# A change to a kernel

A Trainium2 kernel in raw Bass. Each change is traced through the code before it is run; then its result is given, and at the end why.

## The inputs

The reference program's inputs, by name, type and shape:

~~~text
x: float32 [16, 256, 512]
ctx_1024: float32 [16, 256, 256]
mask_BxS2_bf1: bool [16, 256]
L0_xattn_Wq: float32 [512, 2048]
L0_xattn_Wk: float32 [256, 1024]
L0_xattn_Wv: float32 [256, 1024]
L0_xattn_Wo: float32 [2048, 512]
L0_ffn_gate_w: float32 [32, 512]
L0_ffn_gate_bias: float32 [32]
L0_ffn_w1: float32 [32, 512, 256]
L0_ffn_w2: float32 [32, 256, 512]
L0_ffn_w3: float32 [32, 512, 256]
L0_ffn_shared_gate: float32 [512, 512]
L0_ffn_shared_up: float32 [512, 512]
L0_ffn_shared_down: float32 [512, 512]
~~~

## The kernel

This version passes the check below. Parts that the changes do not touch are left out, as marked.

~~~python
from contextlib import ExitStack
from itertools import groupby
import numpy as np
import concourse.bass as bass
import concourse.mybir as mybir
F32, F16, U32, U8 = mybir.dt.float32, mybir.dt.float16, mybir.dt.uint32, mybir.dt.uint8
ALU = mybir.AluOpType
ACT = mybir.ActivationFunctionType
AX = mybir.AxisListType
P = 128
B, T, D = 16, 256, 512
S, DC = 256, 256
HEADS, KV, HD = 16, 8, 128
PAIR = HEADS // KV
E, TOPK, GROUPS, TOPG = 32, 4, 4, 2
F, FS = 256, 512
ROUTE_SCALE = 2.0
CAP = 2 * (2 * 256 * TOPK // E)
N = B * T
EPG = E // GROUPS
TB, SB, KD, KC, FB, FSB = T // P, S // P, D // P, DC // P, F // P, FS // P
TURNS = B * KV
CELLS = PAIR * TB
assert CAP == P
W_S = 64.0
X_S = 64.0
# ... lines 27 to 33 left out
SCORE_SCALE = 1.0 / float(np.sqrt(np.float32(HD)))
# ... lines 35 to 54 left out
class Split:
    def __init__(self, hi, lo):
        self.hi, self.lo = hi, lo
    def __getitem__(self, at):
        return Split(self.hi[at], self.lo[at])
# ... lines 60 to 67 left out
def build(nc, x, ctx_t, mask, mask_cols, wq, wk, wv, wo, gate_t, gate_bias, w1, w2, w3,
          shared_gate, shared_up, shared_down, out):
    stack = ExitStack()
    with stack:
        def sbuf(name, shape, dt=F32):
            return stack.enter_context(nc.sbuf_tensor(name, [P] + list(shape), dt))
        def split(name, shape):
            both = sbuf(name, [2] + list(shape), F16)
            if len(shape) == 1:
                return Split(both[:, 0, :], both[:, 1, :])
            return Split(both[:, 0], both[:, 1])
        def signal(name):
            return stack.enter_context(nc.semaphore(name))
# ... lines 81 to 83 left out
        x2t_kept = nc.dram_tensor("x2t_kept", (3, P, 2 * KD * T), F16, kind="Internal").ap()
        slot_table = nc.dram_tensor("slot_table", (CAP * E, 2), U32, kind="Internal").ap()
        sizes = [(KC, KV * HD), (KC, KV * HD), (KD, HEADS * HD), (HEADS, D), (SB, KV * HD), (SB, KV * HD),
                 (CELLS, S), (CELLS, S), (CELLS, S)]
        arena = sbuf("arena", [sum(2 * k * n for k, n in sizes)], F16)
        def carve():
            at = 0
            for k, n in sizes[:-3]:
                yield Split(*(arena[:, at + i * k * n:at + (i + 1) * k * n].rearrange("p (k n) -> p k n", k=k)
# ... lines 93 to 97 left out
        wv_s, wk_s, wq_s, wo_s, v_s0, v_s1, probs_at, p_rows_at, p_both_at = carve()
        v_s = [v_s0, v_s1]
# ... lines 100 to 104 left out
        x_in = [sbuf(f"x_in{n}", [TB, D]) for n in range(2)]
        xn_half = sbuf("xn_half", [TB, 2, D], F16)
        xn_both = [sbuf(f"xn_both{n}", [2, KD, T], F16) for n in range(2)]
        xn_t = [Split(both[:, 0], both[:, 1]) for both in xn_both]
        ctx_in = sbuf("ctx_in", [KC, S])
        ctx_both = [sbuf(f"ctx_both{n}", [2, KC, S], F16) for n in range(2)]
        ctx_s = [Split(both[:, 0], both[:, 1]) for both in ctx_both]
        mask_in = sbuf("mask_in", [S], U8)
        mask_add = [sbuf(f"mask_add{n}", [S]) for n in range(2)]
        mask_cols_in = sbuf("mask_cols_in", [B * SB], U8)
        value_scale = sbuf("value_scale", [B * SB])
        q_t = split("q_t", [PAIR * T])
        k_both = sbuf("k_both", [2, S], F16)
        k_t = Split(k_both[:, 0, :], k_both[:, 1, :])
        probs = probs_at.bitcast(F32).rearrange("p (c s) -> p c s", c=CELLS)
        neg_max = sbuf("neg_max", [CELLS])
# ... lines 121 to 129 stand in the diff
        var_eps = [sbuf(f"var_eps{n}", [TB]) for n in range(2)]
        rstd = [sbuf(f"rstd{n}", [TB]) for n in range(2)]
        minus_half = sbuf("minus_half", [TB])
        x1 = sbuf("x1", [TB, D])
        xn2_half = sbuf("xn2_half", [TB, 2, D], F16)
        xn2_both = sbuf("xn2_both", [2, KD, T], F16)
        xn2_t = Split(xn2_both[:, 0], xn2_both[:, 1])
        spare = weight_in[0][:, :].rearrange("p (n t d) -> p n t d", n=2, t=TB)
        xn2_full = spare[:, 1]
        def xn_full(b):
            return x1[:, :, :] if b < 2 else spare[:, 0]
        tanh_g = sbuf("tanh_g", [T])
        gated = sbuf("gated", [T])
        hidden = sbuf("hidden", [T])
        h_t = split("h_t", [FSB, T])
        bias_row = sbuf("bias_row", [E])
# ... lines 146 to 176 left out
        expert_w = [Split(arena[:, 2 * n * EW:(2 * n + 1) * EW], arena[:, (2 * n + 1) * EW:(2 * n + 2) * EW])
# ... lines 178 to 181 left out
        rows_t = [Split(both[:, 0], both[:, 1]) for both in rows_both]
# ... lines 183 to 187 left out
        expert_h_t = [Split(*(half[:, n * FB * P:(n + 1) * FB * P].rearrange("p (f c) -> p f c", f=FB)
# ... lines 189 to 196 left out
            return x2t_place[LATE.index(z)] if z in LATE[:4] else xn2_both[:, :, :, :]
        def late_x2t(n):
            return Split(x2t_place[n % 4][:, 0], x2t_place[n % 4][:, 1])
        late_hidden = [hidden, mask_add[0]]
        late_h_t = [h_t, Split(*(both[:, :, :, :].rearrange("p h k s -> p (h k s)").rearrange("p (f t) -> p f t", f=FSB)
                                 for both in ctx_both))]
        shared_y = [[weight_in[0][:, (2 * n + t) * D:(2 * n + t + 1) * D] for t in range(TB)] for n in range(2)]
        ps_score = [bank("ps_score0"), bank("ps_score1")]
        ps_fill = [bank("ps_fill0"), bank("ps_fill1")]
        ps_head = bank("ps_head")
        ps_query = bank("ps_query")
        ps_out = [bank("ps_out0"), bank("ps_out1")]
        ps_last = [ps[:, :].bitcast(F16) for ps in ps_score]
        ps_rows = ps_fill[1][:, :].bitcast(F16)
        ps_piece = [ps_fill[0], ps_query]
        consts = signal("consts")
        in_x = [signal(f"in_x{n}") for n in range(2)]
        in_ctx, in_mask, in_const, out_blank = (signal(n) for n in ("in_ctx", "in_mask", "in_const", "out_blank"))
        in_weight = [signal(f"in_weight{n}") for n in range(2)]
        turned, xt_turned, x2t_turned, out_rows, out_xn2, in_table = (signal(n) for n in ("turned", "xt_turned", "x2t_turned", "out_rows", "out_xn2", "in_table"))
        scattered = [signal(f"scattered{n}") for n in range(2)]
        gathered = [signal(f"gathered{n}") for n in range(3)]
        in_expert = [signal(f"in_expert{n}") for n in range(AHEAD)]
        out_x2t = signal("out_x2t")
        in_x2t = [signal(f"in_x2t{n}") for n in range(3)]
        added_first, added = signal("added_first"), signal("added")
        pe_key, pe_query, pe_value, pe_score, pe_head, pe_out = (
            signal(n) for n in ("pe_key", "pe_query", "pe_value", "pe_score", "pe_head", "pe_out"))
        pe_x2t, pe_gate, pe_rank, pe_up, pe_down = (
            signal(n) for n in ("pe_x2t", "pe_gate", "pe_rank", "pe_up", "pe_down"))
        pe_rows, pe_eup, pe_eht, pe_ey = (signal(n) for n in ("pe_rows", "pe_eup", "pe_eht", "pe_ey"))
        weight_hi, xn_hi, key_hi, query_hi, value_hi, head_hi, xn2_hi, ctx_hi, norm_hi = (
            signal(n) for n in ("weight_hi", "xn_hi", "key_hi", "query_hi", "value_hi", "head_hi", "xn2_hi", "ctx_hi",
                                "norm_hi"))
        glu_hi, eht_hi = signal("glu_hi"), signal("eht_hi")
        expert_hi = [signal(f"expert_hi{n}") for n in range(3)]
        weight_lo, xn_lo, key_lo, query_lo, value_lo, head_lo, xn2_lo, ctx_lo, norm_lo = (
            signal(n) for n in ("weight_lo", "xn_lo", "key_lo", "query_lo", "value_lo", "head_lo", "xn2_lo", "ctx_lo",
# ... lines 235 to 242 stand in the diff
            signal(n) for n in ("gate_exp", "used", "weighed", "placed", "slotted"))
        ident_halved, last_copied, rows_copied = (signal(n) for n in ("ident_halved", "last_copied", "rows_copied"))
        tanhed, hid, shared_done, staged = (signal(n) for n in ("tanhed", "hid", "shared_done", "staged"))
        table_scaled, etanhed, ehid, scaled_y = (signal(n) for n in ("table_scaled", "etanhed", "ehid", "scaled_y"))
        dve_own, pool_own = signal("dve_own"), signal("pool_own")
        CONSTS = 13
        def rows_of(w):
            return w.rearrange("(k p) n -> p k n", p=P)
        jobs = [("wk", wk_s, rows_of(wk), KC, KV * HD),
                (("wq", 0), wq_s[:, :, 0:512], rows_of(wq)[:, :, 0:512], KD, 512),
                ("wv", wv_s, rows_of(wv), KC, KV * HD)]
        for c in range(4):
            at = slice(c * 512, (c + 1) * 512)
            if c:
                jobs.append((("wq", c), wq_s[:, :, at], rows_of(wq)[:, :, at], KD, 512))
            jobs.append((("wo", c), wo_s[:, 4 * c:4 * c + 4, :], rows_of(wo)[:, 4 * c:4 * c + 4, :], 4, D))
# ... lines 259 to 277 left out
        def second(b, j):
            a, z = b + 1, b - 1
            if b == 0:
                tiles = [(b_, half, s) for b_ in (0, 1) for half in range(2) for s in range(SB)][SB:]
# ... lines 282 to 287 left out
        before = {}
        for bank_no, first_use in ((0, [("value", 0, 0, 1)]), (1, [("key", 0), ("value", 0, 0, 0)])):
            held = list(first_use)
            for i in range(TURNS):
# ... lines 292 to 295 left out
                if bank_no == 1 and i + 1 < TURNS:
# ... lines 297 to 333 left out
        def sync_program(sp):
# ... lines 335 to 340 left out
            def load_x(b):
                if b >= 2:
                    sp.wait_ge(x1_done, TB * (b - 1))
                sp.dma_start(x_in[b % 2][:, :, :], x[b * T:(b + 1) * T, :].rearrange("(t p) d -> p t d", p=P)).then_inc(
# ... lines 345 to 350 left out
            def load_mask(b):
                if b:
                    sp.wait_ge(masked, b)
                sp.dma_start(mask_in[:, :], mask[b:b + 1, :].broadcast_to([P, S])).then_inc(in_mask, 16)
            def store_rows(z, t):
# ... lines 356 to 359 left out
                r = z * T + t * P
                sp.dma_start(out[r:r + P, :], x1[:, t, :]).then_inc(out_rows, 16)
            def store_xn2(z):
                sp.wait_ge(xn2_lo, TB * (z + 1))
                sp.dma_start(xn2_rows[z * T:(z + 1) * T, :].rearrange("(t p) d -> p t d", p=P),
                             xn2_half[:, :, :, :].rearrange("p t h d -> p t (h d)")).then_inc(out_xn2, 16)
            def turn_xn(b, t):
# ... lines 367 to 369 left out
                sp.dma_start_transpose(xn_both[b % 2][:, :, :, t * P:(t + 1) * P].rearrange("p h k c -> p (h k) c"),
                                       xn_half[:, t, :, :].rearrange("p h d -> p (h d)")).then_inc(xt_turned, 16)
            def turn_xn2(z, t):
                if z > DEFER + 2:
                    sp.wait_ge(pe_gate, z)
                    sp.wait_ge(out_x2t, 16 * (z - DEFER - 2))
                elif z:
                    sp.wait_ge(pe_up, FSB * min(z, DEFER))
                if z == DEFER:
                    sp.wait_ge(weight_lo, split_rows[-1])
                sp.wait_ge(xn2_lo, TB * z + t + 1)
                sp.dma_start_transpose(x2t_both(z)[:, :, :, t * P:(t + 1) * P].rearrange("p h k c -> p (h k) c"),
                                       xn2_half[:, t, :, :].rearrange("p h d -> p (h d)")).then_inc(x2t_turned, 16)
            def keep_x2t(z):
                sp.wait_ge(x2t_turned, 16 * TB * (z + 1))
                sp.dma_start(x2t_kept[z - LATE[4]], xn2_both[:, :, :, :].rearrange("p h k t -> p (h k t)")).then_inc(
                    out_x2t, 16)
            def load_x2t(n):
                sp.wait_ge(out_x2t, 48)
                sp.wait_ge(pe_up, ups(n - 4, FSB))
# ... lines 390 to 402 stand in the diff
                    sp.wait_ge(pe_query, TURNS)
                    if over_wo(e):
                        sp.wait_ge(pe_out, TURNS)
                else:
                    sp.wait_ge(expert_lo[2], e - AHEAD + 1)
                sig = in_expert[e % AHEAD]
                for n, part in enumerate((w1, w3)):
                    sp.dma_start(w[:, n * THIRD:(n + 1) * THIRD], part[e].rearrange("(p k) n -> p (k n)", p=P)).then_inc(
                        sig, 16)
                sp.dma_start(w[:, 2 * THIRD:], w2[e].rearrange("(p k) n -> p (k n)", p=P)).then_inc(sig, 16)
            load_x(0)
            load_ctx(0)
            load_weight(0)
            load_weight(1)
            load_mask(0)
            sp.dma_start(mask_cols_in[:, :], mask_cols).then_inc(in_const, 16)
# ... lines 419 to 431 left out
            for i in range(TURNS):
# ... lines 433 to 463 left out
            sp.wait_ge(out_rows, 16 * TB * B)
            sp.wait_ge(out_xn2, 16 * B)
            sp.wait_ge(out_blank, 48)
        def pool_program(pool):
# ... lines 468 to 500 left out
            def x_norm(b):
# ... lines 502 to 505 left out
                for t in range(TB):
                    pool.tensor_scalar(xn_full(b)[:, t, :], x_in[b % 2][:, t, :], mean_var[0][:, t, 0:1],
                                       rstd[0][:, t:t + 1], ALU.subtract, ALU.mult).then_inc(x_normed, 1)
            def x1_norm(z):
                pool.wait_ge(x1_rstd, z + 1)
                if z:
                    pool.wait_ge(xn2_lo, TB * z)
                else:
                    pool.wait_ge(weight_lo, split_rows[12])
                for t in range(TB):
                    pool.tensor_scalar(xn2_full[:, t, :], x1[:, t, :], mean_var[1][:, t, 0:1], rstd[1][:, t:t + 1],
                                       ALU.subtract, ALU.mult).then_inc(x1_normed, 1)
            def ctx_high(b):
                pool.wait_ge(in_ctx, 16 * (b + 1))
                if b >= 2:
                    pool.wait_ge(pe_key, KV * (b - 1))
                pool.tensor_scalar(ctx_s[b % 2].hi, ctx_in[:, :, :], C_S, 1.0, ALU.mult, ALU.mult).then_inc(ctx_hi, 1)
            def mask_bias(b):
                pool.wait_ge(in_mask, 16 * (b + 1))
                if b >= 2:
                    pool.wait_ge(maxed, CELLS * KV * (b - 1))
                pool.tensor_scalar(mask_add[b % 2][:, :], mask_in[:, :], -1.0, MASKED, ALU.add, ALU.mult).then_inc(
                    masked, 1)
# ... lines 529 to 538 stand in the diff
                    pool.wait_ge(pe_down, TB * z)
                pool.tensor_scalar(h_t.hi[:, f, :], hidden[:, :], 1.0, 1.0, ALU.mult, ALU.mult).then_inc(glu_hi, 1)
                pool.wait_ge(glu_hi, FSB * z + f + 1)
                pool.tensor_tensor(h_t.lo[:, f, :], hidden[:, :], h_t.hi[:, f, :], ALU.subtract).then_inc(glu_lo, 1)
            def late_split(k):
                kind, n, f = PIECES[k]
                if kind == "d":
                    return
                u, both, src = ups(n, f), late_h_t[n % 2], late_hidden[f % 2]
                pool.wait_ge(hid, u + 1)
                pool.wait_ge(glu_lo, u)
                if n == 1:
                    pool.wait_ge(pe_key, TURNS)
                else:
                    pool.wait_ge(pe_down, downs(n - 1, 0) if n else downs(0, 0))
                pool.tensor_scalar(both.hi[:, f, :], src[:, :], 1.0, 1.0, ALU.mult, ALU.mult).then_inc(glu_hi, 1)
                pool.wait_ge(glu_hi, u + 1)
                pool.tensor_tensor(both.lo[:, f, :], src[:, :], both.hi[:, f, :], ALU.subtract).then_inc(glu_lo, 1)
            def add_shared(n):
                for t in range(TB):
                    r = LATE[n] * T + t * P
                    pool.wait_ge(staged, TB * n + t + 1)
                    if t == 0:
                        pool.wait_ge(out_rows, 16 * TB * (LATE[n] + 1))
# ... lines 563 to 566 left out
            def record(z, t):
                if t == 0:
                    if z >= 2:
                        pool.wait_ge(scattered[z % 2], 16 * TB * TOPK * (z // 2))
                    pool.iota(entry[z % 2][:, :, :, 0], pattern=[[P, TB], [0, TOPK]], base=z * T,
# ... lines 572 to 582 left out
            def expert_high(e):
# ... lines 584 to 586 left out
                else:
                    pool.wait_ge(pe_out, TURNS)
# ... lines 589 to 606 left out
            for i in range(TURNS):
# ... lines 608 to 647 left out
            pool.dma_start(table[:, :, :].rearrange("p e c -> p (e c)"),
                           slot_table.rearrange("(p e) c -> p (e c)", e=E)).then_inc(in_table, 16)
            expert_high(2)
            pool.wait_ge(in_table, 16)
            pool.wait_ge(out_xn2, 16 * B)
# ... lines 653 to 659 left out
            pool.wait_ge(out_rows, 16 * TB * B)
# ... lines 661 to 673 left out
        def act_program(act):
            def weight_high(n, k):
# ... lines 676 to 678 left out
                act.activation(dst.hi[:, k], weight_buf(n)[:, k], ACT.Copy, scale=W_S).then_inc(weight_hi, 1)
            def key_high(i):
                act.wait_ge(pe_key, i + 1)
                if i:
                    act.wait_ge(pe_score, PAIR * i)
                act.activation(k_t.hi, ps_fill[1][:, 0:S], ACT.Copy, scale=1.0 / (W_S * C_S)).then_inc(key_hi, 1)
            def query_high(i):
                act.wait_ge(pe_query, i + 1)
                if i:
                    act.wait_ge(pe_score, PAIR * i)
                act.activation(q_t.hi, ps_query[:, :], ACT.Copy, scale=1.0 / (W_S * X_S)).then_inc(query_hi, 1)
            def value_high(ps, b, half, s):
                act.wait_ge(pe_value, 4 * b + 2 * half + s + 1)
                if b >= 2:
                    act.wait_ge(pe_head, KV * (b - 1))
                n = b * SB + s
                act.activation(v_s[b % 2].hi[:, s, half * 512:(half + 1) * 512], ps[:, :], ACT.Copy,
                               scale=value_scale[:, n:n + 1]).then_inc(value_hi, 1)
            def xn_high(b, t):
                act.wait_ge(x_normed, TB * b + t + 1)
                if b:
                    act.wait_ge(xt_turned, 16 * TB * b)
                act.activation(xn_half[:, t, 0, :], xn_full(b)[:, t, :], ACT.Copy, scale=X_S).then_inc(xn_hi, 1)
            def xn2_high(z, t):
                act.wait_ge(x1_normed, TB * z + t + 1)
                if z:
                    act.wait_ge(x2t_turned, 16 * TB * z)
                    act.wait_ge(out_xn2, 16 * z)
                else:
                    act.wait_ge(out_blank, 48)
                act.activation(xn2_half[:, t, 0, :], xn2_full[:, t, :], ACT.Copy, scale=X_S).then_inc(xn2_hi, 1)
            def last_copy(t):
                act.wait_ge(pe_x2t, t + 1)
                act.activation(x2t_both(B - 1)[:, :, :, t * P:(t + 1) * P], ps_last[t].rearrange(
                    "p (h k c) -> p h k c", h=2, k=KD), ACT.Copy, scale=1.0).then_inc(last_copied, 1)
            def store_last():
                z = B - 1
                act.dma_start(xn2_rows[z * T:(z + 1) * T, :].rearrange("(t p) d -> p t d", p=P),
                              xn2_half[:, :, :, :].rearrange("p t h d -> p t (h d)")).then_inc(out_xn2, 16)
                for t in range(TB):
                    r = z * T + t * P
                    act.dma_start(out[r:r + P, :], x1[:, t, :]).then_inc(out_rows, 16)
            def piece(k):
                kind, n, at = PIECES[k]
                ps = ps_piece[k % 2]
                if kind == "u":
# ... lines 725 to 727 left out
                    act.activation(tanh_g[:, :], ps[:, 0:T], ACT.Tanh, scale=0.5 * GLU).then_inc(tanhed, 1)
                    if BY_POOL <= k < EARLY:
# ... lines 730 to 733 left out
                        act.activation(both.hi[:, at, :], late_hidden[at % 2][:, :], ACT.Copy, scale=1.0).then_inc(
                            glu_hi, 1)
                else:
# ... lines 737 to 741 left out
                    act.activation(shared_y[n % 2][at], ps[:, :], ACT.Copy, scale=1.0 / (HS_S * W_S)).then_inc(staged, 1)
            def gate_exp_neg(ps, z):
                act.wait_ge(pe_gate, z + 1)
                act.activation(exp_neg[:, :, :], ps[:, 0:TB * E].rearrange("p (t e) -> p t e", e=E), ACT.Exp,
                               scale=-1.0 / (W_S * X_S)).then_inc(gate_exp, 1)
            def shared_tanh(ps, z, f):
                act.wait_ge(pe_up, FSB * z + f + 1)
                if z or f:
                    act.wait_ge(hid, FSB * z + f)
                act.activation(tanh_g[:, :], ps[:, 0:T], ACT.Tanh, scale=0.5 * GLU).then_inc(tanhed, 1)
            def filler(use, ps):
                if use is None:
                    return
                kind, *at = use
                if kind == "value":
                    value_high(ps, *at)
                elif kind == "gate":
                    gate_exp_neg(ps, *at)
                elif kind == "up":
                    shared_tanh(ps, *at)
            def exps(i):
                for c in range(CELLS):
# ... lines 764 to 769 stand in the diff
                    act.wait_ge(pe_out, i)
                act.activation(o_t.hi, ps_head[:, :], ACT.Copy, scale=1.0 / P_S).then_inc(head_hi, 1)
            def expert_high(e, part):
                if part == 0:
                    act.wait_ge(in_expert[e % AHEAD], 48 * (e // AHEAD + 1))
                    if e >= HELD:
                        act.wait_ge(pe_eup, e - HELD + 1)
                    else:
                        act.wait_ge(pe_out, TURNS)
                at = slice(part * THIRD, (part + 1) * THIRD)
                act.activation(expert_w[e % HELD].hi[:, at], expert_in[e % AHEAD][:, at], ACT.Copy, scale=W_S).then_inc(
                    expert_hi[part], 1)
            def copy_rows(e):
                act.wait_ge(pe_rows, e + 1)
                if e >= 2:
                    act.wait_ge(pe_eup, e - 1)
                act.activation(rows_both[e % 2], ps_rows.rearrange("p (h k c) -> p h k c", h=2, k=KD), ACT.Copy,
                               scale=1.0).then_inc(rows_copied, 1)
            def expert_tanh(e):
# ... lines 789 to 791 left out
                act.activation(expert_tanh_g, ps_score[e % 2][:, 0:F], ACT.Tanh, scale=0.5 * GLU).then_inc(etanhed, 1)
            def expert_ht_high(e):
# ... lines 794 to 796 left out
                act.activation(expert_h_t[e % 2].hi, ps_head[:, 0:FB * P].rearrange("p (f c) -> p f c", f=FB), ACT.Copy,
                               scale=1.0).then_inc(eht_hi, 1)
            def scale_y(e):
# ... lines 800 to 802 left out
                else:
                    act.wait_ge(out_rows, 16 * TB * B)
                    act.wait_ge(out_xn2, 16 * B)
                act.activation(expert_y[e % 4], ps_out[e % 2][:, :], ACT.Copy, scale=slot_weight[:, e:e + 1]).then_inc(
# ... lines 807 to 817 left out
            query_high(0)
            act.wait_ge(value_scaled, 1)
            for i in range(TURNS + 1):
                b, j = divmod(i, KV)
                here = split_in.get(i, ())
                if i < TURNS:
                    exps(i)
                if i == 0:
                    value_high(ps_fill[1], 0, 0, 0)
                    value_high(ps_fill[0], 0, 0, 1)
                if here:
                    weight_high(here[0], 0)
                if i < TURNS:
                    filler(first(b, j), ps_fill[1])
                else:
                    piece(1)
                if here:
# ... lines 835 to 840 stand in the diff
                    query_high(i + 1)
                if here:
                    weight_high(here[0], 3)
                if i < TURNS:
                    filler(second(b, j), ps_fill[0])
                if i + 1 < TURNS:
                    key_high(i + 1)
                for n in here[1:]:
                    for k in range(jobs[n][3]):
                        weight_high(n, k)
                if i >= TURNS - 1:
                    piece((i - TURNS + 1) * 2)
                if j == 3 and b + 1 < B and i < TURNS:
                    for t in range(TB):
                        xn_high(b + 1, t)
                if j == 1 and b and i < TURNS:
                    for t in range(TB):
# ... lines 858 to 899 left out
        def dve_program(dve):
            own = Own(dve_own)
            def weight_low(n, k):
                _, dst, _, _, _ = jobs[n]
                dve.wait_ge(weight_hi, split_rows[n] - jobs[n][3] + k + 1)
                dve.scalar_tensor_tensor(dst.lo[:, k], weight_buf(n)[:, k], W_S, dst.hi[:, k], ALU.mult,
                                         ALU.subtract).then_inc(weight_lo, 1)
# ... lines 907 to 921 left out
            def x_norm(b):
                dve.wait_ge(x_rstd, b + 1)
                for t in range(TB):
                    dve.tensor_scalar(xn_full(b)[:, t, :], x_in[b % 2][:, t, :], mean_var[0][:, t, 0:1], rstd[0][:, t:t + 1],
                                      ALU.subtract, ALU.mult).then_inc(x_normed, 1)
            def residual(z, t):
                if t == 0:
                    dve.wait_ge(pe_out, KV * (z + 1))
                    dve.wait_ge(out_rows, 16 * TB * z)
# ... lines 931 to 939 left out
            def x1_norm(z):
                dve.wait_ge(x1_rstd, z + 1)
                for t in range(TB):
                    dve.tensor_scalar(xn2_full[:, t, :], x1[:, t, :], mean_var[1][:, t, 0:1], rstd[1][:, t:t + 1],
                                      ALU.subtract, ALU.mult).then_inc(x1_normed, 1)
            def ctx_low(b):
                dve.wait_ge(ctx_hi, b + 1)
                dve.scalar_tensor_tensor(ctx_s[b % 2].lo, ctx_in[:, :, :], C_S, ctx_s[b % 2].hi, ALU.mult,
                                         ALU.subtract).then_inc(ctx_lo, 1)
            def key_low(i):
                dve.wait_ge(key_hi, i + 1)
                dve.scalar_tensor_tensor(k_t.lo, ps_fill[1][:, 0:S], 1.0 / (W_S * C_S), k_t.hi, ALU.mult,
                                         ALU.subtract).then_inc(key_lo, 1)
            def query_low(i):
                dve.wait_ge(query_hi, i + 1)
                dve.scalar_tensor_tensor(q_t.lo, ps_query[:, :], 1.0 / (W_S * X_S), q_t.hi, ALU.mult,
                                         ALU.subtract).then_inc(query_lo, 1)
            def value_low(ps, b, half, s):
                dve.wait_ge(value_hi, 4 * b + 2 * half + s + 1)
                n, cols = b * SB + s, slice(half * 512, (half + 1) * 512)
                dve.scalar_tensor_tensor(v_s[b % 2].lo[:, s, cols], ps[:, :], value_scale[:, n:n + 1],
                                         v_s[b % 2].hi[:, s, cols], ALU.mult, ALU.subtract).then_inc(value_lo, 1)
            def xn_rest(b, t):
                dve.wait_ge(xn_hi, TB * b + t + 1)
                dve.scalar_tensor_tensor(xn_half[:, t, 1, :], xn_full(b)[:, t, :], X_S, xn_half[:, t, 0, :], ALU.mult,
                                         ALU.subtract).then_inc(xn_lo, 1)
            def xn2_rest(z, t):
                dve.wait_ge(xn2_hi, TB * z + t + 1)
                dve.scalar_tensor_tensor(xn2_half[:, t, 1, :], xn2_full[:, t, :], X_S, xn2_half[:, t, 0, :], ALU.mult,
                                         ALU.subtract).then_inc(xn2_lo, 1)
            def shared_glu(ps, z, f):
                dve.wait_ge(tanhed, FSB * z + f + 1)
                dve.scalar_tensor_tensor(gated[:, :], tanh_g[:, :], 1.0, ps[:, 0:T], ALU.add, ALU.mult).then_inc(*own.up())
# ... lines 973 to 975 left out
                dve.scalar_tensor_tensor(hidden[:, :], gated[:, :], 0.5 * GLU * GLU * HS_S, ps[:, T:2 * T], ALU.mult,
                                         ALU.mult).then_inc(hid, 1)
            def piece(k):
# ... lines 979 to 983 left out
                dve.scalar_tensor_tensor(gated[:, :], tanh_g[:, :], 1.0, ps[:, 0:T], ALU.add, ALU.mult).then_inc(*own.up())
                dve.wait_ge(*own.now())
                dve.wait_ge(glu_lo, u - 1 if k else u)
                dve.scalar_tensor_tensor(late_hidden[f % 2][:, :], gated[:, :], 0.5 * GLU * GLU * HS_S, ps[:, T:2 * T],
                                         ALU.mult, ALU.mult).then_inc(hid, 1)
            def piece_rest(k):
# ... lines 990 to 992 left out
                dve.scalar_tensor_tensor(both.lo[:, f, :], late_hidden[f % 2][:, :], 1.0, both.hi[:, f, :], ALU.mult,
                                         ALU.subtract).then_inc(glu_lo, 1)
# ... lines 995 to 1002 left out
                                  taken[:, :].unsqueeze(1).broadcast_to([P, TB, E]), ALU.add).then_inc(*own.up())
                dve.wait_ge(*own.now())
                dve.tensor_tensor(taken[:, :], ps[:, TB * E:(TB + 1) * E], taken[:, :], ALU.add).then_inc(placed, 1)
            def filler(use, ps):
                if use is None:
                    return
                kind, *at = use
                if kind == "value":
                    value_low(ps, *at)
                elif kind == "up":
                    shared_glu(ps, *at)
                elif kind == "rank":
                    place(ps, *at)
                elif kind == "down":
                    add_shared(ps, *at)
            def maxima(i):
# ... lines 1019 to 1026 stand in the diff
                        dve.wait_ge(pe_score, PAIR * i + h + 1)
                    dve.tensor_tensor_reduce(
                        out=probs[:, c, :], in0=ps_score[h][:, t * S:(t + 1) * S], in1=mask_add[b % 2][:, :],
                        scale=-SCORE_SCALE, scalar=3e38, op0=ALU.add, op1=ALU.min,
                        accum_out=neg_max[:, c:c + 1]).then_inc(maxed, 1)
            def prob_scales(i):
                dve.wait_ge(exped, CELLS * (i + 1))
                dve.reciprocal(prob_inv[:, :], prob_sum[:, :]).then_inc(*own.up())
                dve.wait_ge(*own.now())
                dve.tensor_scalar(prob_scale[:, :], prob_inv[:, :], P_S, None, ALU.mult).then_inc(prob_scaled, 1)
                dve.wait_ge(prob_scaled, i + 1)
# ... lines 1038 to 1045 stand in the diff
                    head_lo, 1)
            full = [P, TB, GROUPS, GROUPS]
            by_group = biased[:, :, :].rearrange("p t (g e) -> p (t g) e", g=GROUPS)
            def choose_0(z):
                dve.wait_ge(gate_exp, z + 1)
                dve.tensor_scalar(exp_neg[:, :, :], exp_neg[:, :, :], 1.0, None, ALU.add).then_inc(*own.up())
                dve.wait_ge(*own.now())
                dve.reciprocal(score[:, :, :], exp_neg[:, :, :]).then_inc(*own.up())
                dve.wait_ge(*own.now())
                dve.tensor_tensor(biased[:, :, :], score[:, :, :], bias_row[:, :].unsqueeze(1).broadcast_to([P, TB, E]),
                                  ALU.add).then_inc(*own.up())
            def choose_1():
                flat = biased[:, :, :].rearrange("p t e -> p (t e)")
                dve.wait_ge(*own.now())
                for g in range(TB * GROUPS):
                    dve.max(group_top[:, g, :], flat[:, g * EPG:(g + 1) * EPG]).then_inc(*own.up())
            def choose_2():
# ... lines 1063 to 1138 left out
            def expert_low(e, part):
                dve.wait_ge(expert_hi[part], e + 1)
                at = slice(part * THIRD, (part + 1) * THIRD)
                dve.scalar_tensor_tensor(expert_w[e % HELD].lo[:, at], expert_in[e % AHEAD][:, at], W_S,
                                         expert_w[e % HELD].hi[:, at], ALU.mult, ALU.subtract).then_inc(
# ... lines 1144 to 1154 left out
            def expert_ht_low(e):
                dve.wait_ge(eht_hi, e + 1)
                dve.scalar_tensor_tensor(expert_h_t[e % 2].lo, ps_head[:, 0:FB * P].rearrange("p (f c) -> p f c", f=FB),
                                         1.0, expert_h_t[e % 2].hi, ALU.mult, ALU.subtract).then_inc(eht_lo, 1)
# ... lines 1159 to 1170 left out
            dve.tensor_scalar(value_scale[:, :], mask_cols_in[:, :], V_S / (W_S * C_S), None, ALU.mult).then_inc(
                value_scaled, 1)
            dve.wait_ge(value_scaled, 1)
# ... lines 1174 to 1176 left out
            for i in range(TURNS + 1):
# ... lines 1178 to 1180 left out
                live, routed = i < TURNS, i < TURNS and b > 0
# ... lines 1182 to 1210 left out
                if j == 7 and routed:
                    dve.wait_ge(*own.now())
                    pick(position)
                    find_slots(z)
                late_head = i < TURNS and first(b, j) is not None and first(b, j)[0] in ("value", "down")
                if live:
                    prob_scales(i)
                    filler(first(b, j), ps_fill[1])
                else:
                    piece(1)
                if here:
                    weight_low(here[0], 1)
                if i and not late_head:
                    head_low(i - 1)
                if live:
                    probs_low(i, range(0, CELLS // 2))
# ... lines 1227 to 1233 stand in the diff
                    choose_0(z)
                if i + 1 < TURNS:
                    query_low(i + 1)
                if here:
                    weight_low(here[0], 3)
                if j == 3 and routed:
                    choose_1()
                if live:
                    filler(second(b, j), ps_fill[0])
                if i + 1 < TURNS:
                    key_low(i + 1)
                if i >= TURNS - 1:
                    piece((i - TURNS + 1) * 2)
                if j == 4 and routed:
                    choose_5()
                    choose_6()
# ... lines 1250 to 1301 left out
            dve.wait_ge(in_table, 16)
# ... lines 1303 to 1317 left out
        def pe_program(pe):
            def products(dst, pairs, start=True, stop=True):
                for n, (a, b) in enumerate(pairs):
                    pe.matmul(dst, a.hi, b.hi, start=start and n == 0, stop=False)
                    pe.matmul(dst, a.hi, b.lo, start=False, stop=False)
                    m = pe.matmul(dst, a.lo, b.hi, start=False, stop=stop and n == len(pairs) - 1)
                return m
# ... lines 1325 to 1328 left out
            def query(i, h):
                b, g = divmod(i, KV)
                if h == 0:
                    pe.wait_ge(xt_turned, 16 * TB * (b + 1))
# ... lines 1333 to 1335 left out
                n = (g * PAIR + h) * HD
                m = products(ps_query[:, h * T:(h + 1) * T],
                             [(wq_s[:, k, n:n + HD], xn_t[b % 2][:, k, :]) for k in range(KD)])
                if h == PAIR - 1:
                    m.then_inc(pe_query, 1)
            def key(i):
# ... lines 1342 to 1346 left out
                products(ps_fill[1][:, 0:S], [(wk_s[:, k, g * HD:(g + 1) * HD], ctx_s[b % 2][:, k, :])
                                              for k in range(KC)]).then_inc(pe_key, 1)
            def value(ps, b, half, s):
                pe.wait_ge(ctx_lo, b + 1)
                pe.wait_ge(weight_lo, prepared["wv"])
                products(ps[:, :], [(ctx_s[b % 2][:, k, s * P:(s + 1) * P], wv_s[:, k, half * 512:(half + 1) * 512])
# ... lines 1353 to 1359 left out
            def x2t_ready(z):
                if z < B - 1:
                    pe.wait_ge(x2t_turned, 16 * TB * (z + 1))
                else:
                    pe.wait_ge(last_copied, TB)
            def gate(ps, z):
                x2t_ready(z)
                pe.wait_ge(weight_lo, prepared["gate"])
                turned_rows = Split(x2t_both(z)[:, 0], x2t_both(z)[:, 1])
                for t in range(TB):
                    m = products(ps[:, t * E:(t + 1) * E],
# ... lines 1371 to 1381 left out
            def up(ps, z, f):
                x2t_ready(z)
                pe.wait_ge(weight_lo, prepared["su"])
                for n, w in enumerate((sg_s, su_s)):
                    m = products(ps[:, n * T:(n + 1) * T],
                                 [(w[:, k, f * P:(f + 1) * P], xn2_t[:, k, :]) for k in range(KD)])
                m.then_inc(pe_up, 1)
            def down(ps, z, t):
                pe.wait_ge(glu_lo, FSB * (z + 1))
                pe.wait_ge(weight_lo, prepared["sd"])
                products(ps[:, :], [(h_t[:, f, t * P:(t + 1) * P], sd_s[:, f, :]) for f in range(FSB)]).then_inc(pe_down, 1)
            def piece(k):
# ... lines 1394 to 1397 left out
                elif k == 1:
                    pe.wait_ge(query_lo, TURNS)
                else:
                    pe.wait_ge(*emptied(before["end", 0]))
                if kind == "u":
# ... lines 1403 to 1406 left out
                    for m_, w in enumerate((sg_s, su_s)):
                        m = products(ps[:, m_ * T:(m_ + 1) * T],
                                     [(w[:, k_, at * P:(at + 1) * P], late_x2t(n)[:, k_, :]) for k_ in range(KD)])
                    m.then_inc(pe_up, 1)
                else:
                    pe.wait_ge(glu_lo, ups(n, FSB))
                    products(ps[:, :], [(late_h_t[n % 2][:, f, at * P:(at + 1) * P], sd_s[:, f, :])
# ... lines 1414 to 1423 left out
                    gate(ps, *at)
                elif kind == "rank":
                    rank(ps, *at)
                elif kind == "up":
                    up(ps, *at)
                elif kind == "down":
                    down(ps, *at)
            def scores(i):
                pe.wait_ge(query_lo, i + 1)
                pe.wait_ge(key_lo, i + 1)
                if i:
                    pe.wait_ge(maxed, CELLS * i)
                for h in range(PAIR):
                    for t in range(TB):
                        c = h * T + t * P
                        m = products(ps_score[h][:, t * S:(t + 1) * S], [(q_t[:, c:c + P], k_t)])
# ... lines 1440 to 1451 stand in the diff
                if g % 2 == 0:
                    pe.wait_ge(weight_lo, prepared["wo", g // 2])
                if g == 0 and b:
                    pe.wait_ge(x1_done, TB * b)
                for t in range(TB):
                    m = products(ps_out[t][:, :], [(o_t[:, h * T + t * P:h * T + (t + 1) * P], wo_s[:, g * PAIR + h, :])
                                                   for h in range(PAIR)], start=g == 0, stop=g == KV - 1)
                m.then_inc(pe_out, 1)
            def expert_rows(e):
                pe.wait_ge(gathered[e % 3], 16 * (e // 3 + 1))
                if e:
                    pe.wait_ge(rows_copied, e)
                else:
                    pe.wait_ge(placed, B)
                rows = rows_in[e % 3].rearrange("c (h p k) -> c h k p", h=2, k=KD)
                for n in range(2 * KD):
                    m = pe.transpose(ps_rows[:, n * P:(n + 1) * P], rows[:, n // KD, n % KD, :], ident_half)
                m.then_inc(pe_rows, 1)
            def expert_up(e):
# ... lines 1471 to 1477 left out
                w = Split(*(half[:, 0:2 * THIRD].rearrange("p (m k n) -> p k m n", m=2, k=KD)
                            for half in (expert_w[e % HELD].hi, expert_w[e % HELD].lo)))
                products(ps_score[e % 2][:, :].rearrange("p (m n) -> p m n", m=2),
                         [(rows_t[e % 2][:, k, :], w[:, k]) for k in range(KD)]).then_inc(pe_eup, 1)
            def expert_hidden(e):
# ... lines 1483 to 1485 left out
                else:
                    pe.wait_ge(head_lo, TURNS)
                cols = expert_h.rearrange("c (p f) -> c f p", f=FB)
                transposes(ps_head, [cols[:, f, :] for f in range(FB)], pe_eht)
            def expert_down(e):
# ... lines 1491 to 1497 left out
                products(ps_out[e % 2][:, :], [(expert_h_t[e % 2][:, f, :], w[:, f * D:(f + 1) * D])
# ... lines 1499 to 1501 left out
            for h in range(PAIR):
                query(0, h)
            for i in range(TURNS + 1):
                b, j = divmod(i, KV)
                if i < TURNS:
# ... lines 1507 to 1510 left out
                if i + 1 < TURNS:
                    query(i + 1, 0)
                if i < TURNS:
# ... lines 1514 to 1518 left out
                if i + 1 < TURNS:
                    query(i + 1, 1)
                if i < TURNS:
                    filler(second(b, j), ps_fill[0])
                if i + 1 < TURNS:
                    key(i + 1)
                if i >= TURNS - 1:
                    piece((i - TURNS + 1) * 2)
# ... lines 1527 to 1532 left out
            pe.wait_ge(maxed, CELLS * TURNS)
# ... lines 1534 to 1563 left out
def kernel(x, ctx_1024, mask_BxS2_bf1, L0_xattn_Wq, L0_xattn_Wk, L0_xattn_Wv, L0_xattn_Wo, L0_ffn_gate_w, L0_ffn_gate_bias,
# ... lines 1565 to 1568 left out
    arrays = {
        "x": np.asarray(x).reshape(N, D),
        "ctx_t": np.asarray(ctx_1024).reshape(B * S, DC).T,
        "mask": mask,
        "mask_cols": mask.reshape(B * SB, P).T,
        "wq": L0_xattn_Wq, "wk": L0_xattn_Wk, "wv": L0_xattn_Wv, "wo": L0_xattn_Wo,
        "gate_t": np.asarray(L0_ffn_gate_w).T,
# ... lines 1576 to 1585 left out
    return got.results[0]["out_rows_dram"][:N].reshape(B, T, D)
~~~

## The check

Each version is built for the chip and then run in the instruction-level simulator with its race detector on. The run must end, and the outputs must be finite and agree with the reference within bounds. A version can fail by a data race, a semaphore race, a deadlock, NaN or inf, wrong values, a read of memory that it has not written, or a refusal by the build. The simulator fills memory that was never written with NaN and refuses most reads of bytes that still belong to an earlier tile.

## Change 1, to the kernel above

~~~diff
--- before.py
+++ after.py
@@ -121,9 +121,9 @@
         prob_sum = sbuf("prob_sum", [CELLS])
         prob_inv = sbuf("prob_inv", [CELLS])
         prob_scale = sbuf("prob_scale", [CELLS])
-        p_rows = p_rows_at.rearrange("p (h c s) -> p h c s", h=2, c=CELLS)
-        p_both = p_both_at.rearrange("p (h c s t) -> p h c s t", h=2, c=CELLS, s=SB)
-        p_t = [Split(p_both[:, 0, :, s, :], p_both[:, 1, :, s, :]) for s in range(SB)]
+        p_rows = p_rows_at.rearrange("p (c h s) -> p c h s", c=CELLS, h=2)
+        p_both = p_both_at.rearrange("p (c h s t) -> p c h s t", c=CELLS, h=2, s=SB)
+        p_t = [Split(p_both[:, :, 0, s, :], p_both[:, :, 1, s, :]) for s in range(SB)]
         o_t = split("o_t", [PAIR * T])
         stats = [sbuf(f"stats{n}", [TB, 6]) for n in range(2)]
         mean_var = [sbuf(f"mean_var{n}", [TB, 2]) for n in range(2)]
@@ -235,8 +235,8 @@
                                 "norm_lo"))
         glu_lo, eht_lo = signal("glu_lo"), signal("eht_lo")
         expert_lo = [signal(f"expert_lo{n}") for n in range(3)]
-        value_scaled, masked, maxed, exped, prob_scaled = (
-            signal(n) for n in ("value_scaled", "masked", "maxed", "exped", "prob_scaled"))
+        value_scaled, masked, maxed, exped, prob_scaled, last_scaled, last_lo = (
+            signal(n) for n in ("value_scaled", "masked", "maxed", "exped", "prob_scaled", "last_scaled", "last_lo"))
         x_stats, x_rstd, x_normed = (signal(n) for n in ("x_stats", "x_rstd", "x_normed"))
         x1_done, x1_stats, x1_rstd, x1_normed = (signal(n) for n in ("x1_done", "x1_stats", "x1_rstd", "x1_normed"))
         gate_exp, used, weighed, placed, slotted = (
@@ -390,13 +390,18 @@
                 sp.dma_start(x2t_place[n % 4].rearrange("p h k t -> p (h k t)"), x2t_kept[n - 4]).then_inc(
                     in_x2t[n - 4], 16)
             def turn_probs(i):
-                if i:
-                    sp.wait_ge(pe_head, i)
-                    sp.wait_ge(turned, 16 * i)
-                sp.wait_ge(norm_hi, CELLS * (i + 1))
-                sp.wait_ge(norm_lo, CELLS * (i + 1))
-                sp.dma_start_transpose(p_both[:, :, :, :, :].rearrange("p h c s t -> p (h c s) t"),
-                                       p_rows[:, :, :, :].rearrange("p h c s -> p (h c s)")).then_inc(turned, 16)
+                for h in range(PAIR):
+                    cells = slice(h * TB, (h + 1) * TB)
+                    if i and h == 0:
+                        sp.wait_ge(pe_head, i)
+                    sp.wait_ge(norm_hi, CELLS * i + (h + 1) * TB)
+                    if h == 0:
+                        sp.wait_ge(norm_lo, (CELLS - 1) * i + TB)
+                    else:
+                        sp.wait_ge(norm_lo, (CELLS - 1) * (i + 1))
+                        sp.wait_ge(last_lo, i + 1)
+                    sp.dma_start_transpose(p_both[:, cells, :, :, :].rearrange("p c h s t -> p (c h s) t"),
+                                           p_rows[:, cells, :, :].rearrange("p c h s -> p (c h s)")).then_inc(turned, 16)
             def load_expert(e):
                 w = expert_in[e % AHEAD]
                 if e < AHEAD:
@@ -529,10 +534,16 @@
             def probs_high(i):
                 pool.wait_ge(prob_scaled, i + 1)
                 if i:
-                    pool.wait_ge(turned, 16 * i)
-                for c in range(CELLS):
-                    pool.tensor_scalar(p_rows[:, 0, c, :], probs[:, c, :], prob_scale[:, c:c + 1], 1.0, ALU.mult,
+                    pool.wait_ge(turned, 16 * PAIR * i)
+                for c in range(CELLS - 1):
+                    pool.tensor_scalar(p_rows[:, c, 0, :], probs[:, c, :], prob_scale[:, c:c + 1], 1.0, ALU.mult,
                                        ALU.mult).then_inc(norm_hi, 1)
+                c = CELLS - 1
+                pool.wait_ge(last_scaled, i + 1)
+                pool.tensor_scalar(p_rows[:, c, 0, :], probs[:, c, :], 1.0, 1.0, ALU.mult, ALU.mult).then_inc(norm_hi, 1)
+                pool.wait_ge(norm_hi, CELLS * (i + 1))
+                pool.tensor_tensor(p_rows[:, c, 1, :], probs[:, c, :], p_rows[:, c, 0, :], ALU.subtract).then_inc(
+                    last_lo, 1)
             def hidden_split(z, f):
                 pool.wait_ge(hid, FSB * z + f + 1)
                 if z:
@@ -764,6 +775,11 @@
                     act.wait_ge(maxed, CELLS * i + c + 1)
                     act.activation(probs[:, c, :], probs[:, c, :], ACT.Exp, bias=neg_max[:, c:c + 1], scale=-1.0,
                                    accum_out=prob_sum[:, c:c + 1]).then_inc(exped, 1)
+            def scale_last(i):
+                act.wait_ge(prob_scaled, i + 1)
+                c = CELLS - 1
+                act.activation(probs[:, c, :], probs[:, c, :], ACT.Copy, scale=prob_scale[:, c:c + 1]).then_inc(
+                    last_scaled, 1)
             def head_high(i):
                 act.wait_ge(pe_head, i + 1)
                 if i:
@@ -835,6 +851,8 @@
                     weight_high(here[0], 1)
                 if i:
                     head_high(i - 1)
+                if i < TURNS:
+                    scale_last(i)
                 if here:
                     weight_high(here[0], 2)
                 if i + 1 < TURNS:
@@ -1019,8 +1037,9 @@
                 b = i // KV
                 dve.wait_ge(masked, b + 1)
                 if i:
-                    dve.wait_ge(norm_lo, CELLS * i)
+                    dve.wait_ge(norm_lo, (CELLS - 1) * i)
                     dve.wait_ge(norm_hi, CELLS * i)
+                    dve.wait_ge(last_lo, i)
                 for c in range(CELLS):
                     h, t = divmod(c, TB)
                     if t == 0:
@@ -1038,8 +1057,8 @@
             def probs_low(i, cells):
                 for c in cells:
                     dve.wait_ge(norm_hi, CELLS * i + c + 1)
-                    dve.scalar_tensor_tensor(p_rows[:, 1, c, :], probs[:, c, :], prob_scale[:, c:c + 1],
-                                             p_rows[:, 0, c, :], ALU.mult, ALU.subtract).then_inc(norm_lo, 1)
+                    dve.scalar_tensor_tensor(p_rows[:, c, 1, :], probs[:, c, :], prob_scale[:, c:c + 1],
+                                             p_rows[:, c, 0, :], ALU.mult, ALU.subtract).then_inc(norm_lo, 1)
             def head_low(i):
                 dve.wait_ge(head_hi, i + 1)
                 dve.scalar_tensor_tensor(o_t.lo, ps_head[:, :], 1.0 / P_S, o_t.hi, ALU.mult, ALU.subtract).then_inc(
@@ -1227,7 +1246,7 @@
                 if i and late_head:
                     head_low(i - 1)
                 if live:
-                    probs_low(i, range(CELLS // 2, CELLS))
+                    probs_low(i, range(CELLS // 2, CELLS - 1))
                 if here:
                     weight_low(here[0], 2)
                 if j == 3 and routed:
@@ -1440,12 +1459,15 @@
                     m.then_inc(pe_score, 1)
             def attend(i):
                 b, g = divmod(i, KV)
-                pe.wait_ge(turned, 16 * (i + 1))
                 pe.wait_ge(value_lo, 4 * b + 2 * (g // 4) + SB)
                 if i:
                     pe.wait_ge(head_lo, i)
-                products(ps_head[:, :], [(v_s[b % 2][:, s, g * HD:(g + 1) * HD], p_t[s]) for s in range(SB)]).then_inc(
-                    pe_head, 1)
+                for h in range(PAIR):
+                    pe.wait_ge(turned, 16 * (PAIR * i + h + 1))
+                    cells = slice(h * TB, (h + 1) * TB)
+                    m = products(ps_head[:, h * T:(h + 1) * T].rearrange("p (c t) -> p c t", c=TB),
+                                 [(v_s[b % 2][:, s, g * HD:(g + 1) * HD], p_t[s][:, cells, :]) for s in range(SB)])
+                m.then_inc(pe_head, 1)
             def project(i):
                 b, g = divmod(i, KV)
                 pe.wait_ge(head_lo, i + 1)
~~~

### Trace

1. The diff, hunk by hunk.
 - `p_rows`, `p_both`, `p_t`: cell axis moves outside the hi/lo axis; same arena bytes.
 - New semaphores `last_scaled`, `last_lo`; `norm_lo` drops to CELLS-1 = 3 per turn.
 - `turn_probs`: two transposes per turn on `turned`; the `turned` wait is gone.
 - `probs_high` (Pool): cells 0-2 as before; cell 3 comes from scaled `probs`, and Pool writes its lo half.
 - `scale_last` (ScalarE): new, scales `probs[:, 3]` in place; called after `head_high(i - 1)`.
 - `maxima`: waits 3i, 4i and `last_lo` i.
 - `probs_low`: new indexing, second call covers only cell 2.
 - `attend`: two halves, each with its own wait on `turned`, into halves of `ps_head`.

2. Layout. TB = 2, SB = 2, PAIR = 2, CELLS = 4. `p_rows` is [P, 4, 2, 256] and `p_both` is [P, 4, 2, 2, 128], both 2048 f16 as in `(CELLS, S)` doubled. For h = 1, `cells` is 2:4: the source is 2·2·256 = 1024 columns, 8 blocks of 128; the destination is [P, 8, 128]. Block order is (c, h, s) on both sides, so the halves match. The dtype is 2 bytes, the issuer is SP and the destination is SBUF, as the DMA transpose requires.

3. Matmul operands. `p_t[s]` is [P, 4, 128]; `[:, cells, :]` through `Split.__getitem__` gives [P, 2, 128], stepping 512 elements between cells. The destination `ps_head[:, h*256:(h+1)*256]` viewed as [P, 2, 128] has the same shape. N = 256 fits a bank. The column order h·T + t·P is what `project` reads out of `o_t`, so values line up.

4. Does the second group's `start` in the `ps_head` bank damage the first? The first group's six matmuls all precede it on the PE, and matmuls complete in program order. The Trainium skill's PSUM page says `first_mm` clears bits and not data. Group 0 adds nothing afterwards, so its sums stand. `pe_head` rises on the last matmul; `wait_ge(head_lo, i)` still precedes both.

5. The cell-3 chain. DVE sets `prob_scaled` to i+1 after all four `exped`. ScalarE waits for that and rewrites `probs[:, 3]`. Is anybody else reading that cell? Pool's loop stops at cell 2, and `probs_low` covers `range(0, 2)` and `range(2, 3)`. Pool waits `last_scaled` i+1, writes hi, waits `norm_hi` 4(i+1), then writes lo. `maxima(i+1)` waits `last_lo` i+1 before rewriting `probs`. For i = 0: 1, 4, 1; for i = 127: 128, 512, 128. `prob_scale` is rewritten only in `prob_scales(i+1)`, behind `exped` increments which ScalarE makes after `scale_last(i)` on its FIFO queue. This chain is ordered.

6. Counts on `norm_lo`. For h = 0 SP waits 3i+2 (cells 0, 1) and 4i+2 on `norm_hi`; for h = 1, 3(i+1), 4i+4 and `last_lo` i+1. Turn 0: 2/2, then 3/4/1. Turn 5: 17/22, then 18/24/6. Each count has one producing queue. They agree with the producers.

7. Could `scale_last` close a cycle? ScalarE reaches it after `head_high(i-1)`, which needs `pe_head` i, thus `attend(i-1)`, thus both transposes of turn i-1, thus `last_scaled` i, made one ScalarE iteration earlier. DVE reaches `prob_scales(i)` before `head_low(i-1)`, needing only exps made earlier in ScalarE's iteration. No cycle shows. Pool's placement of `probs_high` and `hidden_split` within the turn is left out, so a longer cycle through the fillers cannot be ruled out.

8. Reuse of `p_rows` and `p_both`. Pool waits `turned` 32i, the full total of all earlier transposes, before rewriting `p_rows`; DVE's lo writes follow `norm_hi` of turn i, and so inherit it. SP waits `pe_head` i before the h = 0 transpose, and the h = 1 transpose is later in SP's program, so earlier matmul reads are done before either starts.

9. The removed `sp.wait_ge(turned, 16 * i)`. Across turns, `pe_head` i implies that PE saw `turned` at 32i, so no transpose of an earlier turn is still in flight when turn i starts. What about within a turn? SP issues h = 0, waits `norm_hi`, `norm_lo` and `last_lo`, and issues h = 1. None of these waits depends on the first transpose having landed: Pool and DVE produce all of turn i's rows once `turned` stood at 32i. So both transposes can be in flight, both raising `turned`.

10. What waits on `turned` in between? `pe.wait_ge(turned, 16 * (PAIR * i + h + 1))`. Turn 0, h = 0: threshold 16. The skill's DMA page says that the 16 is made of one increment per participating engine as each finishes, that HWDGE writes the remaining 16-k at once, and that two DMAs in flight on one semaphore can meet a threshold before the first has landed. With, say, 10 from h = 0 and 6 from h = 1 the count is 16, and PE would read `p_both[:, 0:2]` with part unwritten or stale. In turn 5 the threshold 176 can be met from 160 likewise.

11. Does SP's queue order rescue it? The same page says completion is not FIFO per issuing engine, so no. Do other waits show the same pattern? `xt_turned` and `x2t_turned` also carry two DMAs, but their printed waits are at multiples of 16·TB, where every increment is required; `in_expert` waits 48 for three. In `attend` the h = 1 threshold 32(i+1) is of that sound kind; only the h = 0 threshold is intermediate. Nothing orders the h = 1 increments after that wait.

12. Weighing. Layout, counts, PSUM groups and the cell-3 chain close. What stays open is the middle threshold on `turned`, which increments of two unordered DMAs can meet, from turn 0. The stale read of `p_both` follows from it, so the semaphore race is met first; the unseen filler order is a lesser risk. The forecast is a semaphore race on `turned`.

Verdict before the run: it fails with a semaphore race (chance of passing: 10 in 100).

### Result

The version failed with a semaphore race.

~~~text
SemaphoreRace: PE (I-14330) waits for semaphore $109 turned >= 16, which can be met by SP (I-77) (incremented it to 16) and also by SP (I-81) (incremented it to 32): on hardware the wait may pass after either.
~~~

## Trying a fix

Steps 9 to 11 found this fault. In the message, I-77 and I-81 are SP's h = 0 and h = 1 transposes of turn 0, and I-14330 is PE's wait for 16 in `attend(0)`. A count per half would repair it; a wait between the transposes would undo their overlap.

~~~diff
--- before.py
+++ after.py
@@ -236,4 +236,5 @@
         glu_lo, eht_lo = signal("glu_lo"), signal("eht_lo")
         expert_lo = [signal(f"expert_lo{n}") for n in range(3)]
+        half_turned = [turned, signal("turned_last")]
         value_scaled, masked, maxed, exped, prob_scaled, last_scaled, last_lo = (
             signal(n) for n in ("value_scaled", "masked", "maxed", "exped", "prob_scaled", "last_scaled", "last_lo"))
@@ -402,5 +403,6 @@
                         sp.wait_ge(last_lo, i + 1)
                     sp.dma_start_transpose(p_both[:, cells, :, :, :].rearrange("p c h s t -> p (c h s) t"),
-                                           p_rows[:, cells, :, :].rearrange("p c h s -> p (c h s)")).then_inc(turned, 16)
+                                           p_rows[:, cells, :, :].rearrange("p c h s -> p (c h s)")).then_inc(
+                        half_turned[h], 16)
             def load_expert(e):
                 w = expert_in[e % AHEAD]
@@ -535,5 +537,6 @@
                 pool.wait_ge(prob_scaled, i + 1)
                 if i:
-                    pool.wait_ge(turned, 16 * PAIR * i)
+                    for sem in half_turned:
+                        pool.wait_ge(sem, 16 * i)
                 for c in range(CELLS - 1):
                     pool.tensor_scalar(p_rows[:, c, 0, :], probs[:, c, :], prob_scale[:, c:c + 1], 1.0, ALU.mult,
@@ -1464,5 +1467,5 @@
                     pe.wait_ge(head_lo, i)
                 for h in range(PAIR):
-                    pe.wait_ge(turned, 16 * (PAIR * i + h + 1))
+                    pe.wait_ge(half_turned[h], 16 * (i + 1))
                     cells = slice(h * TB, (h + 1) * TB)
                     m = products(ps_head[:, h * T:(h + 1) * T].rearrange("p (c t) -> p c t", c=TB),
~~~

Each semaphore now gains 16 a turn from one transpose. The next turn's increment follows `pe_head` i+1, so it comes after PE's wait for 16(i+1); Pool's waits for 16i precede the rows that turn i transposes. The new risk is one more semaphore. A left-out wait that still counts `norm_lo` in fours, or a cycle through the left-out fillers, could have been hidden by the first fault. Neither shows in print, so a pass is likely. Chance of passing: 86 in 100.

The patched version passed the check.

The run confirms the cure in the check; the patched version was not run on a chip. Each half now has its own count, which both PE and Pool follow, and the two transposes may still overlap. No order is added between the transposes and no part of the change is given up, at the price of one more semaphore. Neither the `norm_lo` wait nor the filler cycle that the forecast feared, both guesses at left-out lines, stopped the run.

## Why change 1 failed

The deciding rule is on the Trainium skill's DMA page: the 16 counts engines that finish independently, completion is not FIFO per issuing engine, and two DMAs in flight on one semaphore can fill a threshold before the first has landed. By that rule a chip could be harmed too (not run). The earlier kernel sent one transpose per turn, with `sp.wait_ge(turned, 16 * i)` before each later one.

The trace in hindsight. The forecast was right. Steps 9 and 10 decided it: no wait between the two transposes needs the first to land, and the h = 0 threshold lies between their increments. Recounted, turn 0 waits 16 of 32 and turn 5 waits 176, from 160 towards 192; the counts in step 6 (17/22, then 18/24/6) also hold.

Step 7 left a longer cycle open because Pool's placement of `probs_high` and `hidden_split` is not printed. The patched version keeps that order, and the check met no deadlock. That pass also bears out, in the simulator only, the layout, the split `ps_head` groups and the cell-3 chain of steps 2 to 6. The trace named no second fault, and the run showed none.

To carry over. When one DMA is split into several on the same semaphore and a consumer waits for each part, check that the increments of each later part are ordered after the earlier wait, or after the increments which that wait counts. If neither holds, a threshold short of the full total does not show which part has landed.
